# A change to a kernel

A Trainium2 kernel in raw Bass. Each change is traced through the code before it is run; then its result is given, and at the end why.

## The inputs

From the reference program:

~~~python
kernel_name = 'mk_xattn_ffn_d4_seqx_r8_3d54bd'
~~~

The reference program's inputs, by name, type and shape:

~~~text
x: float32 [4, 256, 128]
ctx_1024: float32 [4, 512, 128]
mask_BxS2_bf0: bool [4, 512]
L0_xattn_Wq: float32 [128, 1024]
L0_xattn_bq: float32 [1024]
L0_xattn_Wk: float32 [128, 1024]
L0_xattn_bk: float32 [1024]
L0_xattn_Wv: float32 [128, 1024]
L0_xattn_bv: float32 [1024]
L0_xattn_Wo: float32 [1024, 128]
L0_xattn_bo: float32 [128]
L0_ffn_W_r: float32 [128, 128]
L0_ffn_W_k: float32 [128, 128]
L0_ffn_W_v: float32 [128, 128]
L0_ffn_mu_r: float32 [128]
L0_ffn_mu_k: float32 [128]
L1_xattn_w_query: float32 [128, 16, 64]
L1_xattn_b_query: float32 [16, 1, 64]
L1_xattn_w_value: float32 [128, 16, 64]
L1_xattn_b_value: float32 [16, 1, 64]
L1_xattn_w_key: float32 [128, 16, 64]
L1_xattn_b_key: float32 [16, 1, 64]
L1_xattn_w_projection: float32 [16, 128, 64]
L1_xattn_b_projection: float32 [1, 128]
L1_ffn_g_info: float32 [12, 2, 128]
L1_ffn_W_qkv: float32 [128, 384]
L1_ffn_W_proj: float32 [128, 128]
L1_ffn_b_proj: float32 [128]
L2_ffn_enc_W: float32 [128, 256]
L2_ffn_enc_b: float32 [256]
L2_ffn_s2c_W: float32 [256, 64]
L2_ffn_s2c_b: float32 [64]
L2_ffn_rW1: float32 [64, 64]
L2_ffn_rb1: float32 [64]
L2_ffn_rW2: float32 [64, 8]
L2_ffn_rb2: float32 [8]
L2_ffn_We1: float32 [8, 64, 128]
L2_ffn_be1: float32 [8, 128]
L2_ffn_We2: float32 [8, 128, 64]
L2_ffn_be2: float32 [8, 64]
L2_ffn_c2s_W: float32 [64, 256]
L2_ffn_c2s_b: float32 [256]
L2_ffn_dec_W: float32 [256, 128]
L2_ffn_dec_b: float32 [128]
L2_ffn_ln_g: float32 [128]
L2_ffn_ln_b: float32 [128]
L3_xattn_Wq: float32 [128, 128]
L3_xattn_bq: float32 [128]
L3_xattn_Wk: float32 [128, 128]
L3_xattn_bk: float32 [128]
L3_xattn_Wv: float32 [128, 128]
L3_xattn_bv: float32 [128]
L3_xattn_Wo: float32 [128, 128]
L3_xattn_bo: float32 [128]
L3_ffn_Wg: float32 [128, 8]
L3_ffn_bg: float32 [8]
L3_ffn_W1: float32 [8, 128, 128]
L3_ffn_b1: float32 [8, 128]
L3_ffn_W2: float32 [8, 128, 128]
L3_ffn_b2: float32 [8, 128]
~~~

## The kernel

This version passes the check below. Parts that the changes do not touch are left out, as marked.

~~~python
from contextlib import ExitStack
import concourse.bass as bass
from concourse import mybir
F32 = mybir.dt.float32
BF16 = mybir.dt.bfloat16
U8 = mybir.dt.uint8
U32 = mybir.dt.uint32
ALU = mybir.AluOpType
ACT = mybir.ActivationFunctionType
AX = mybir.AxisListType
ds = bass.ds
P = 128
D = 128
B, L, S2 = 4, 256, 512
TILES = B * L // P
QT = L // P
BIG = 1e30
HALFBANK, BANK = 256, 512
# ... lines 19 to 37 left out
C_ROW = 1181
C_EXIT = 1213
C_ZERO = 1217
C_SENT = 1218
C_STOP = 1219
# ... lines 43 to 49 stand in the diff
SCALE8 = float(D8) ** -0.5
class Kit:
    def __init__(self, nc, stack):
        self.nc, self.stack = nc, stack
        self.local = None
        self.stage_done = self.sem("stage_done")
    def sb(self, name, shape, dt=F32):
        return self.stack.enter_context(self.nc.sbuf_tensor(name, shape, dt))
    def lb(self, name, shape, dt=F32):
        return self.local.enter_context(self.nc.sbuf_tensor(name, shape, dt))
# ... lines 60 to 64 left out
class LayerNorm:
    TPS = (6, 7)
    def __init__(self, k):
        self.k = k
        self.stats = k.sb("ln_stats", [P, TILES, 6])
        self.mv = k.sb("ln_mv", [P, TILES, 2])
        self.std = k.sb("ln_std", [P, TILES])
        self.rstd = k.sb("ln_rstd", [P, TILES])
        self.half = k.sb("ln_minus_half", [P, P])
        self.s_half = k.sem("minus_half_set")
        self.s_stats = k.sem("ln_stats_done")
        self.s_mv = k.sem("ln_mean_var_done")
        self.s_std, self.s_prime = k.sem("ln_std_done"), k.sem("ln_root_primed")
        self.s_rstd = k.sem("ln_rstd_done")
        self.s_y = k.sem("ln_y_done")
        self.s_tps = k.sem("ln_transposed")
        self.s_yT = k.sem("ln_yT_done")
    def scalar_prime(self, act):
        act.activation(self.std[:, 0:1], self.half[:, 0:1], ACT.Sqrt, scale=-1.0).then_inc(self.s_prime, 1)
    def scalar_std(self, act, n):
        act.wait_ge(self.s_prime, n + 1)
        act.wait_ge(self.s_mv, TILES * (n + 1))
        act.activation(self.std[:, :], self.mv[:, :, 1], ACT.Sqrt, bias=self.k.cst[:, C_EPS:C_EPS + 1]).then_inc(self.s_std, 1)
# ... lines 88 to 93 left out
    def vector_norm(self, v, n, src, dst):
        v.wait_ge(self.s_std, n + 1)
        v.reciprocal(self.rstd[:, :], self.std[:, :]).then_inc(self.s_rstd, 1)
        v.wait_ge(self.s_rstd, n + 1)
        v.wait_ge(self.s_mv, TILES * (n + 1))
        for t in range(TILES):
            v.tensor_scalar(dst[:, t, :], src[:, t, :], self.mv[:, t, 0:1], self.rstd[:, t:t + 1],
                            ALU.subtract, ALU.mult).then_inc(self.s_y, 1)
# ... lines 102 to 116 left out
        self.probs = k.lb("wide_probs", [P, QT, 2, S2])
# ... lines 118 to 134 left out
class WideAttention:
    PAIRS, R, HD = B * 8, 8, 64
    S = ((0, 1), (2, 3))
    T, G = (4, 5), (6, 7)
# ... lines 139 to 187 left out
    def tensor(self, pe):
        k, w, PS, ident = self.k, self.w, self.k.PS, self.k.ident
        n_kt = self.most // P
        def product(u):
            kind, n = u
            b, r, bank = n // 8, n % 8, PS[:, self.bank(u), :]
            at = self.uses.index(u)
# ... lines 195 to 234 left out
        def scores(n, qt):
# ... lines 236 to 238 left out
            for h in range(2):
                rows = slice(64 * h, 64 * h + 64)
# ... lines 241 to 275 left out
    def vector(self, v):
        k, w, PS = self.k, self.w, self.k.PS
# ... lines 278 to 287 left out
        def maximum(n, qt):
            v.wait_ge(self.w.sc, 2 * (self.n0 + n) + qt + 1)
            v.tensor_reduce(w.nmax[:, (2 * n + qt) % 4, :], PS[:, self.S[qt][0]:self.S[qt][1] + 1, 0:self.keys(qt)], AX.X, ALU.max,
                            negate=True).then_inc(self.w.mx, 1)
# ... lines 292 to 346 left out
        w, PS = self.w, self.k.PS
# ... lines 348 to 396 left out
        self.loaded, self.w_ps, self.w_sb = s("mix_loaded"), s("mix_w_turned"), s("mix_w_ready")
        self.mixed, self.own = s("mix_mixed"), s("mix_vector")
# ... lines 399 to 406 left out
        PS = self.k.PS
# ... lines 408 to 430 left out
        PS = self.k.PS
# ... lines 432 to 436 left out
        yT = self.k.yT[:, :].rearrange("p (b l) -> p b l", b=B)
# ... lines 438 to 456 left out
        PS = self.k.PS
# ... lines 458 to 463 left out
class NarrowAttention:
    S, T, O, G = (0, 1), (2, 3), (4, 5), (6, 7)
    EXTRA = 2 * D8
    ROWS = EXTRA + 3
# ... lines 468 to 485 left out
        self.loaded, self.padded, self.zeroed = s(n + "weights_loaded"), s(n + "weights_padded"), s(n + "zeroed")
# ... lines 487 to 504 left out
        use = lambda kind, i, n: [(kind, i, n)] if 0 <= n < B else []
# ... lines 506 to 572 left out
    def load(self, sp, wq, wk, wv, wo, bo, bq=None, bk=None, bv=None, mask=None, g=None):
# ... lines 574 to 613 left out
        for rows in (self.clsx.rearrange("p t d -> p (t d)"), self.nmax[:, :, :, :, :].rearrange("p q t g e -> p (q t g e)")):
# ... lines 615 to 618 left out
        for rows in (self.qreg[:, :, :, :].rearrange("p b t m -> p (b t m)"), self.v[:, :, :].rearrange("p b c -> p (b c)")):
            act.copy(rows, zero.to_broadcast((P, rows.shape[1]))).then_inc(self.rows_set, 1)
        act.wait_ge(self.rows_set, 5)
        ones = self.v[:, :, D8::32]
        act.activation(ones, zero.unsqueeze(1).to_broadcast((P, 2, ones.shape[2])), ACT.Copy, bias=1.0).then_inc(self.rows_set, 1)
    def vector_find(self, v):
        cst, x = self.k.cst, self.k.x
# ... lines 626 to 680 left out
    def vector_padding(self, v):
        cst = self.k.cst
        v.wait_ge(self.loaded, self.n_loads)
        for bias, one in ((self.bqp, C_QONE), (self.bkp, C_KONE)):
            v.tensor_tensor(bias[:, :], bias[:, :], cst[:, one:one + 1].to_broadcast((P, 2)), ALU.add).then_inc(self.cls_sb, 1)
        v.tensor_scalar(self.ck[:, :], self.mask[:, :].bitcast(U8), -BIG, None, ALU.mult).then_inc(self.cls_sb, 1)
# ... lines 687 to 691 left out
        PS, cst, x = self.k.PS, self.k.cst, self.k.x
# ... lines 693 to 836 left out
        bank = self.k.PS[:, self.bank(("k", i, b)) if b >= self.first_batches() else self.first_keys(i, b), :]
# ... lines 838 to 843 left out
        PS = self.k.PS
# ... lines 845 to 923 left out
        bank = self.free(pe, ("q", 0, b))
# ... lines 925 to 934 left out
        first = b < self.first_batches()
        bank = self.k.PS[:, self.first_keys(i, b), :] if first else self.free(pe, ("k", i, b))
# ... lines 937 to 942 left out
        at = self.uses.index(u)
# ... lines 944 to 948 left out
        PS = self.k.PS
# ... lines 950 to 960 left out
        first = [PS[:, self.first_keys(i, 0), 0:L] for i in range(2)]
# ... lines 962 to 985 left out
        k, PS, cst, ident = self.k, self.k.PS, self.k.cst, self.k.ident
        pe.wait_ge(k.ln.s_yT, self.yT_in)
        rows = lambda g: slice(32 * g, 32 * g + self.ROWS)
# ... lines 989 to 1180 left out
class Warping:
    LANES, E, H, HAND = 16, 32, 128, 2
    SLOTS = H + HAND * (LANES - 1)
    ROW = E + 2
    FAR, STEEP, EXIT = 1e18, 2.0 ** 60, 1000.0
    KEY_CUTS = tuple(range(0, 145, 16)) + (152, SLOTS)
    CELL_CUTS = (0, 8) + tuple(range(16, 145, 16)) + (SLOTS,)
    def __init__(self, k, norm):
        self.yT_in = 2 * (norm + 1)
        self.k = k
        E, SLOTS, LANES, ROW = self.E, self.SLOTS, self.LANES, self.ROW
# ... lines 1192 to 1196 left out
        self.ones = k.lb("w_ones", [P, E])
# ... lines 1198 to 1209 left out
        self.gated = k.lb("w_gated_keys", [P, 2, E + 1])
# ... lines 1211 to 1222 left out
        self.product, self.d2_done, self.dist_done, self.root_done = s("w_products"), s("w_d2_done"), s("w_clamped"), s("w_root_done")
# ... lines 1224 to 1229 left out
        self.after = {}
# ... lines 1231 to 1249 left out
    def pool_ones(self, pool):
        pool.memset(self.ones[:, :], 1.0).then_inc(self.filled, 1)
    def scalar_fill(self, act):
        act.copy(self.ctxTr[:, :, :].rearrange("p b s -> p (b s)"), self.k.ctxT[:, :, :].rearrange("p b s -> p (b s)")[:, ::-1]).then_inc(self.filled, 1)
        ident, zero = self.k.ident, self.k.cst[:, C_EXIT + 4:C_EXIT + 5]
# ... lines 1255 to 1259 left out
    def tensor_distances(self, pe):
        PS, k, E, H = self.k.PS, self.k, self.E, self.H
        pe.wait_ge(k.ln.s_yT, self.yT_in)
        for h in range(8):
# ... lines 1264 to 1271 left out
            for i in range(4):
                p = 4 * (h % 4) + i
                for b in range(B):
                    if h < 4:
                        rows, cols = k.ctxT[:, b, E * p:E * p + E], k.yT[:, b * L:b * L + H]
                    else:
                        rows, cols = self.ctxTr[:, B - 1 - b, E * p:E * p + E], k.yT[:, b * L + H:b * L + L]
                    mm = pe.matmul(PS[32 * b:32 * b + 32, h % 4, i * H:i * H + H], rows, cols, start=True, stop=True)
            mm.then_inc(self.product, 1)
    def tensor_keys(self, pe):
        PS, R, E, ident = self.k.PS, self.R, self.E, self.k.ident
# ... lines 1283 to 1309 left out
    def tensor_cells(self, pe):
        PS, E = self.k.PS, self.E
        first = len(self.KEY_CUTS) - 1
# ... lines 1313 to 1318 left out
    def tensor_expand(self, pe):
        PS, H = self.k.PS, self.H
        pe.wait_ge(self.mt_done, 2)
        for side, context in ((1, self.ctxR), (0, self.k.ctxP)):
            for p in range(self.LANES):
                first = self.HAND * p
# ... lines 1325 to 1340 left out
        PS, E, signs, cst = self.k.PS, self.E, self.signs, self.k.cst
# ... lines 1342 to 1359 left out
    def scalar_cells(self, act):
        PS, E, G, signs, cst = self.k.PS, self.E, self.G, self.signs, self.k.cst
        first = len(self.KEY_CUTS) - 1
# ... lines 1363 to 1373 left out
        PS, k, LANES = self.k.PS, self.k, self.LANES
# ... lines 1375 to 1400 left out
        E, HAND, SLOTS, R, Dz, Mn, after = self.E, self.HAND, self.SLOTS, self.R, self.Dz, self.Mn, self.after
# ... lines 1402 to 1423 left out
    def vector_cross(self, v):
        E, SLOTS, H, R, G, cst, n = self.E, self.SLOTS, self.H, self.R, self.G, self.k.cst, self.SLOTS - self.H + 1
        side, gap, total, at = (self.fin[:, i, 1:E + 1] for i in range(4))
# ... lines 1427 to 1433 left out
        last, before = self.fin[:, 2, 1:E + 1], self.fin[:, 2, 0:E]
# ... lines 1435 to 1445 left out
        v.tensor_reduce(self.least[:, 1:2], side, AX.X, ALU.max).then_inc(self.cross, 1)
# ... lines 1447 to 1450 left out
        v.tensor_reduce(self.best[:, 0:1], self.least_T[:, 0, :], AX.X, ALU.min).then_inc(self.cross, 1)
        v.wait_ge(self.cross, 15)
        v.scalar_tensor_tensor(total, self.least_T[:, 0, :], self.best[:, 0:1], self.least_T[:, 1, :], ALU.is_equal, ALU.mult).then_inc(self.cross, 1)
        v.wait_ge(self.cross, 16)
        v.tensor_reduce(self.best[:, 1:2], total, AX.X, ALU.max).then_inc(self.cross, 1)
# ... lines 1456 to 1458 left out
        v.tensor_scalar(G[:, SLOTS, 1:E + 1], side, 2 * self.EXIT, None, ALU.mult).then_inc(self.cross, 1)
        v.wait_ge(self.cross, 19)
    def vector_backward(self, v):
        E, HAND, SLOTS, G, gated, after = self.E, self.HAND, self.SLOTS, self.G, self.gated, self.after
        below = list(range(1, 32)) + [0]
        v.wait_ge(self.keyed, len(self.KEY_CUTS) - 1)
        for s in reversed(range(SLOTS)):
            if s < SLOTS - 1:
                v.wait_ge(self.back, after["found", s + 1])
            v.scalar_tensor_tensor(gated[:, s % 2, 1:], G[:, s + 1, 1:E + 1], self.EXIT + 0.5, self.key[:, s, :], ALU.is_gt, ALU.mult).then_inc(self.back, 1)
            if HAND - 1 <= s <= SLOTS - 2:
                v.stream_shuffle(G[:, s + 1 - HAND, E + 1:], G[:, s + 1, 0:1], mask=below).then_inc(self.back, 1)
            v.wait_ge(self.back, after["gate", s])
            v.tensor_tensor_scan(G[:, s, 0:E + 1][:, ::-1], self.step[:, :], gated[:, s % 2, :][:, ::-1], G[:, s, E + 1:], ALU.add, ALU.max).then_inc(self.back, 1)
    def vector_expand(self, v):
        cuts = (self.SLOTS, 96, 0)
        for n, (b, a) in enumerate(zip(cuts, cuts[1:])):
            v.wait_ge(self.keyed, len(self.KEY_CUTS) - 1 + self.CELL_CUTS[::-1].index(a))
            v.transpose(self.MT[:, a:b, :].rearrange("p s l -> p (s l)"), self.MH[:, a:b, :].rearrange("p s e -> p (s e)")).then_inc(self.mt_done, 1)
        x, PS = self.k.x, self.k.PS
        v.wait_ge(self.product, 10)
        v.tensor_tensor(x[:, 0::2, :], x[:, 0::2, :], PS[:, 4:8, 0:D], ALU.add)
        v.wait_ge(self.product, 11)
# ... lines 1482 to 1636 stand in the diff
        def done(ins):
            nonlocal n
            ins.then_inc(self.by_v, 1)
# ... lines 1640 to 1669 stand in the diff
        own()
        done(v.reciprocal(self.row[:, :], self.row[:, :]))
        own()
        done(v.tensor_tensor(self.w[:, :, :], self.top[:, :, 0:2], self.row[:, :].unsqueeze(2).to_broadcast((P, TILES, 2)), ALU.mult))
        own()
        for i in range(2):
            done(v.tensor_tensor(self.gates[:, i, :, :], self.k.cst[:, C_IOTA:C_IOTA + NE].unsqueeze(1).to_broadcast((P, TILES, NE)),
                                 by_e(self.atf[:, :, i]), ALU.is_equal))
        own()
# ... lines 1679 to 1714 stand in the diff
        self.yT_in = 2 * (norm + 1)
        self.k = k
        NE = self.NE
        self.wg, self.bg = k.sb("top_wg", [P, NE]), k.sb("top_bg", [P, NE])
        self.w1, self.b1 = k.sb("top_w1", [P, NE, P]), k.sb("top_b1", [P, NE])
        self.w2, self.b2 = k.sb("top_w2", [P, NE, D]), k.sb("top_b2", [NE, D])
        s = k.sem
        self.loaded = s("top_loaded")
        self.product = s("top_product")
        self.by_v, self.by_a = s("top_vector"), s("top_scalar")
    def place(self):
        k, NE = self.k, self.NE
        self.p = k.lb("top_p", [P, TILES, NE])
        self.row = k.lb("top_row", [P, TILES])
        self.top = k.lb("top_top", [P, TILES, 8])
        self.at = k.lb("top_at", [P, TILES, 8], U32)
# ... lines 1731 to 1735 left out
    def load(self, q, Wg, bg, W1, b1, W2, b2):
        pairs = [(self.wg[:, :], Wg), (self.bg[:, :], bg.unsqueeze(0).to_broadcast((P, self.NE))), (self.w1[:, :, :], W1.rearrange("e h i -> h e i")),
                 (self.b1[:, :], b1.rearrange("e i -> i e")), (self.w2[:, :, :], W2.rearrange("e i h -> i e h")), (self.b2[:, :], b2)]
        for dst, src in pairs:
            q.dma_start(dst, src).then_inc(self.loaded, 16)
        self.n_loads = 16 * len(pairs)
    V_OH = 6 + 2 * TILES + 2
    STEPS = 16
# ... lines 1744 to 1750 left out
    def tensor(self, pe):
        PS, k, NE = self.k.PS, self.k, self.NE
# ... lines 1753 to 1757 left out
        half = lambda f: slice(f * BANK, f * BANK + BANK)
# ... lines 1759 to 1787 left out
    def scalar(self, act):
        PS = self.k.PS
# ... lines 1790 to 1792 left out
        for i in range(self.STEPS):
            act.wait_ge(self.product, self.p_hidden(i))
            act.activation(self.h[:, i % 8, (i // 8) * BANK:(i // 8) * BANK + BANK], PS[:, (3, 6)[i % 2], :], ACT.Gelu,
                           bias=self.b1[:, i % 8:i % 8 + 1]).then_inc(self.by_a, 1)
    def vector(self, v):
        PS, NE = self.k.PS, self.NE
        n = 0
        def done(ins):
            nonlocal n
            ins.then_inc(self.by_v, 1)
            n += 1
        def own():
            v.wait_ge(self.by_v, n)
        by_e = lambda a: a.unsqueeze(2).to_broadcast((P, TILES, NE))
# ... lines 1807 to 1845 left out
def build(nc, a, cst_d, out):
    with ExitStack() as stack:
        k = Kit(nc, stack)
        k.PS = stack.enter_context(nc.psum_tensor("PS", [P, 8, BANK], F32))
        k.cst = k.sb("constants", [P, C_END])
        k.ident = k.cst[:, C_ID:C_ID + P]
        k.x = k.sb("x", [P, TILES, D])
        k.y = k.sb("y", [P, TILES, D])
        k.yT = k.sb("yT", [P, B * L])
# ... lines 1855 to 1857 left out
        k.identb = k.sb("ident_bf16", [P, P], BF16)
        k.trib = k.sb("triangle_bf16", [P, P], BF16)
        k.classb = k.sb("classes_bf16", [3, P], BF16)
        k.ln = LayerNorm(k)
# ... lines 1862 to 1865 left out
        l2f = SpikingMoE(k, 5)
        l3x = NarrowAttention(k, "l3x", 6, by_class=False)
# ... lines 1868 to 1897 left out
        def _(sp):
            sp.dma_start(k.x[:, :, :], a["x"].rearrange("b (t p) d -> p (b t) d", p=P)).then_inc(x_in, 16)
            sp.dma_start(k.cst[:, :], cst_d).then_inc(cst_in, 16)
            ctx = a["ctx_1024"]
            sp.dma_start(ctx_nat[:, :, :], ctx.rearrange("b (t p) d -> p (b t) d", p=P)).then_inc(ctx_in, 16)
# ... lines 1903 to 1906 left out
            bias = lambda n: a["L1_xattn_" + n].rearrange("n o h -> (n o h)")
            l1x.load_qk(sp, wide("w_query"), wide("w_key"), bias("b_query"), bias("b_key"))
            l1x.load_vo(sp, wide("w_value"), bias("b_value"), a["L1_xattn_b_projection"].rearrange("o d -> (o d)"), a["L1_xattn_w_projection"])
            for b in range(B):
                sp.dma_start(k.ctxP[32 * b:32 * b + 32, :, :], ctx[b].rearrange("(p e) d -> e p d", e=32)).then_inc(ctxP_in, 16)
# ... lines 1912 to 1917 left out
            sp.wait_ge(k.stage_done, 4 * 8)
            sp.dma_start(out.rearrange("b (t p) d -> p (b t) d", p=P), k.x[:, :, :]).then_inc(out_done, 16)
            sp.wait_ge(out_done, 16)
        @block.gpsimd
        def _(pool):
            ln = k.ln
            pool.memset(ln.half[:, :], -0.5).then_inc(ln.s_half, 1)
            l3x.pool_zero(pool)
            pool.wait_ge(cst_in, 16)
            pool.tensor_copy(k.identb[:, :], k.ident).then_inc(cast_done, 1)
# ... lines 1928 to 1930 left out
            k.meet(pool, 0)
            k.meet(pool, 1)
            l1f.pool_pad(pool)
            k.meet(pool, 2)
# ... lines 1935 to 1941 stand in the diff
            k.meet(pool, 6)
            k.meet(pool, 7)
        @block.tensor
        def _(pe):
# ... lines 1946 to 1948 left out
            for t in range(B * S2 // P):
                mm = pe.transpose(k.PS[:, t // 4, (t % 4) * P:(t % 4) * P + P], ctx_nat[:, t, :], k.ident)
# ... lines 1951 to 2054 left out
        def _(v):
            ln, x, y = k.ln, k.x, k.y
            v.wait_ge(x_in, 16)
            def norm(n, src=x):
                ln.vector_stats(v, n, src)
                ln.vector_norm(v, n, src, y)
                v.wait_ge(ln.s_y, TILES * (n + 1))
# ... lines 2062 to 2075 left out
            norm(4)
            l2x.vector_distances(v)
            l2x.vector_forward(v)
            l2x.vector_cross(v)
            l2x.vector_backward(v)
# ... lines 2081 to 2091 stand in the diff
            l3x.vector(v)
            k.meet(v, 6)
            norm(8)
            l3f.vector(v)
            k.meet(v, 7)
def constants():
    import numpy as np
    c = np.zeros((P, C_END), dtype=np.float32)
# ... lines 2100 to 2109 left out
    for lane in range(32):
        row, mine = 32 * (lane % 16) + np.arange(32), p % 32 == lane
# ... lines 2112 to 2118 left out
    for row in range(3):
# ... lines 2120 to 2123 left out
    for half in range(2):
        mine = (p % 32 // D8 == half) | (p % 32 // 2 == D8)
        c[mine, C_MASK + half] = SCALE8
        for g in range(4):
            c[mine & (p // 32 == g), C_OWN + 4 * half + g] = SCALE8
    for t in range(4):
        for g in range(4):
            head = 8 * (t // 2) + 2 * g + t % 2
            for i in range(REG):
                row = 32 * t + REG * g + i
                c[row, C_DIAG + D8 * head:C_DIAG + D8 * head + D8] = 1.0
# ... lines 2135 to 2140 stand in the diff
    import concourse.bacc as bacc
    from concourse.bass_utils import run_bass_kernel_spmd
    nc = bacc.Bacc("TRN2", target_bir_lowering=False, num_devices=1)
    arrays, args = {}, {}
    for name, value in inputs.items():
        a = np.ascontiguousarray(value)
        if a.dtype == np.bool_:
            a = a.view(np.uint32)
# ... lines 2149 to 2151 left out
    cst = nc.dram_tensor("constants_dram", arrays["constants_dram"].shape, F32, kind="ExternalInput").ap()
# ... lines 2153 to 2156 left out
~~~

## The check

Each version is built for the chip and then run in the instruction-level simulator with its race detector on. The run must end, and the outputs must be finite and agree with the reference within bounds. A version can fail by a data race, a semaphore race, a deadlock, NaN or inf, wrong values, a read of memory that it has not written, or a refusal by the build. The simulator fills memory that was never written with NaN and refuses most reads of bytes that still belong to an earlier tile.

## Change 1, to the kernel above

~~~diff
--- before.py
+++ after.py
@@ -43,7 +43,8 @@
 C_OTHER = 1220
 C_ROUND = 1221
 C_EPS = 1349
-C_END = 1350
+C_SEL = 1350
+C_END = 1358
 REG = 5
 HEADS8, D8 = 16, 8
 HALF8 = HEADS8 // 2 * D8
@@ -1482,155 +1483,226 @@
         v.tensor_tensor(x[:, 1::2, :], x[:, 1::2, :], PS[:, 0, :].rearrange("p (b d) -> p b d", b=B), ALU.add)
 class SpikingMoE:
     NE, M, H = 8, 64, 256
+    STEPS, AHEAD = 8, 5
+    ACC, GATE = (7, 0), (5, 6)
+    HID = ((1, 2), (3, 4))
+    C2S, DEC = ((1, 2), (4, 1)), ((3, 3), (2, 5))
     def __init__(self, k, norm):
         self.norm = norm
         self.k = k
         NE, M, H = self.NE, self.M, self.H
         self.enc_w, self.enc_b = k.sb("moe_enc_w", [P, H]), k.sb("moe_enc_b", [P, 2])
-        self.s2c_w, self.s2c_b = k.sb("moe_s2c_w", [P, 2, M]), k.sb("moe_s2c_b", [M, 1])
-        self.r1_w, self.r1_b = k.sb("moe_router1_w", [M, 64]), k.sb("moe_router1_b", [64, 1])
-        self.r2_w, self.r2_b = k.sb("moe_router2_w", [64, NE]), k.sb("moe_router2_b", [P, NE])
-        self.e1_w, self.e1_b = k.sb("moe_e1_w", [M, NE, P]), k.sb("moe_e1_b", [P, NE])
-        self.e2_w, self.e2_b = k.sb("moe_e2_w", [P, NE, M]), k.sb("moe_e2_b", [NE, M])
-        self.c2s_w, self.c2s_b = k.sb("moe_c2s_w", [M, H]), k.sb("moe_c2s_b", [P, 2])
-        self.dec_w, self.dec_b = k.sb("moe_dec_w", [P, 2, D]), k.sb("moe_dec_b", [1, D])
+        self.s2c_w, self.s2c_b = k.sb("moe_s2c_w", [P, 2, 2, M]), k.sb("moe_s2c_b", [P, 1])
+        self.r1_w, self.r1_b = k.sb("moe_router1_w", [P, 64]), k.sb("moe_router1_b", [P, 1])
+        self.r2_w, self.r2_b = k.sb("moe_router2_w", [P, NE]), k.sb("moe_router2_b", [P, NE])
+        self.e1_w, self.e1_b = k.sb("moe_e1_w", [P, NE // 2, P]), k.sb("moe_e1_b", [P, NE])
+        self.e2_w, self.e2_b = k.sb("moe_e2_w", [P, NE, M]), k.sb("moe_e2_b", [3 * NE, M])
+        self.c2s_w, self.c2s_b = k.sb("moe_c2s_w", [P, H]), k.sb("moe_c2s_b", [P, 2])
+        self.dec_w, self.dec_b = k.sb("moe_dec_w", [P, 2, D]), k.sb("moe_dec_b", [P, D])
         self.ln_g, self.ln_b = k.sb("moe_ln_g", [P, D]), k.sb("moe_ln_b", [P, D])
         s = k.sem
         self.loaded = s("moe_loaded")
         self.product = s("moe_product")
         self.by_v, self.by_a = s("moe_vector"), s("moe_scalar")
-        self.ones_set = s("moe_ones_set")
-        self.P_ENC, self.P_CONT, self.P_R1, self.P_R2 = 0, 4, 6, 8
-        self.P_E1 = self.P_R2 + 1
-        self.P_GT = self.P_E1 + 16
-        self.P_B2 = self.P_GT + 1
-        self.P_E2 = self.P_B2 + 1
-        self.P_OFT = self.P_E2 + TILES
-        self.P_C2S = self.P_OFT + 2
-        self.P_DEC = self.P_C2S + 4
+        self.sel_set, self.bias_parts = s("moe_selector_set"), s("moe_bias_parts")
+        self.shifted = s("moe_x_shifted")
+        halves = [(f, c) for f in range(2) for c in range(2)]
+        order = [("enc",) + fc for fc in halves] + [("cont", f) for f in range(2)] + ["r1", "r2"]
+        order += [("e1", i) for i in range(self.AHEAD)] + ["gates_turned"]
+        for i in range(self.STEPS):
+            order += [("gate", i, 0), ("gate", i, 1)]
+            order += [("e1", i + self.AHEAD)] if i + self.AHEAD < self.STEPS else []
+            order += [("e2", i - 1)] if i else []
+            order += [("c2s", 0, 0), ("c2s", 0, 1)] if i == 5 else [("dec", 0, 0), ("dec", 0, 1)] if i == 6 else []
+        order += [("e2", 7), ("c2s", 1, 0), ("c2s", 1, 1), ("dec", 1, 0), ("dec", 1, 1)]
+        self.p = {name: n + 1 for n, name in enumerate(order)}
+        order = [("enc",) + fc for fc in halves] + ["tanh", "exp"] + [("relu", i, j) for i in range(self.AHEAD) for j in range(2)]
+        order += ["gates"] + [("relu", i, j) for i in range(self.AHEAD, self.STEPS) for j in range(2)]
+        order += [("of", 0), ("sp", 0, 0), ("sp", 0, 1), ("y", 0, 0), ("of", 1), ("sp", 1, 0), ("sp", 1, 1), ("y", 1, 0), ("y", 1, 1)]
+        self.a = {name: n + 1 for n, name in enumerate(order)}
     def place(self):
         k, NE, M = self.k, self.NE, self.M
-        self.ones = k.lb("moe_ones", [1, P])
+        self.sel = k.lb("moe_selector", [3 * NE, NE, P], BF16)
+        self.e2_parts = k.lb("moe_e2_b_parts", [3 * NE, 3, M], BF16)
+        self.e2_rest = k.lb("moe_e2_b_rest", [3 * NE, M])
         self.encT = k.lb("moe_encT", [P, 2, B * L])
-        self.contT = k.lb("moe_contT", [M, B * L])
-        self.tanhT = k.lb("moe_tanhT", [64, B * L])
-        self.p = k.lb("moe_p", [P, TILES, NE])
+        self.contT = k.lb("moe_contT", [P, B * L])
+        self.tanhT = k.lb("moe_tanhT", [P, BANK])
+        self.probs = k.lb("moe_p", [P, TILES, NE])
         self.row = k.lb("moe_row", [P, TILES])
         self.top = k.lb("moe_top", [P, TILES, 8])
         self.at = k.lb("moe_top_at", [P, TILES, 8], U32)
         self.atf = k.lb("moe_top_at_float", [P, TILES, 2])
         self.w = k.lb("moe_w", [P, TILES, 2])
         self.gates = k.lb("moe_gates", [P, 2, TILES, NE])
-        self.gT = k.lb("moe_gatesT", [NE, B * L])
+        self.parts = k.lb("moe_gate_parts", [P, TILES, 3, NE], BF16)
+        self.gT = k.lb("moe_gatesT", [3 * NE, B * L], BF16)
         self.hT = k.lb("moe_hT", [P, NE, B * L])
-        self.gated = k.lb("moe_gated", [P, 2, NE, M])
-        self.of = k.lb("moe_of", [P, TILES, M])
-        self.ofT = k.lb("moe_ofT", [M, B * L])
+        self.ofT = k.lb("moe_ofT", [P, B * L])
         self.spT = k.lb("moe_spT", [P, 2, B * L])
     def load(self, q, enc_W, enc_b, s2c_W, s2c_b, rW1, rb1, rW2, rb2, We1, be1, We2, be2, c2s_W, c2s_b, dec_W, dec_b, ln_g, ln_b):
         halves = lambda b: b.rearrange("(c p) -> p c", p=P)
-        pairs = [(self.enc_w[:, :], enc_W), (self.enc_b[:, :], halves(enc_b)), (self.s2c_w[:, :, :], s2c_W.rearrange("(c p) m -> p c m", p=P)),
-                 (self.s2c_b[:, :], s2c_b.unsqueeze(1)), (self.r1_w[:, :], rW1), (self.r1_b[:, :], rb1.unsqueeze(1)), (self.r2_w[:, :], rW2),
-                 (self.r2_b[:, :], rb2.unsqueeze(0).to_broadcast((P, self.NE))), (self.e1_w[:, :, :], We1.rearrange("e m h -> m e h")),
+        over = lambda b: b.unsqueeze(0).to_broadcast((P, b.shape[0]))
+        pairs = [(self.enc_w[:, :], enc_W), (self.enc_b[:, :], halves(enc_b)), (self.r2_b[:, :], over(rb2)),
                  (self.e1_b[:, :], be1.rearrange("e h -> h e")), (self.e2_w[:, :, :], We2.rearrange("e h m -> h e m")),
-                 (self.e2_b[:, :], be2), (self.c2s_w[:, :], c2s_W), (self.c2s_b[:, :], halves(c2s_b)),
-                 (self.dec_w[:, :, :], dec_W.rearrange("(c p) d -> p c d", p=P)), (self.dec_b[:, :], dec_b.unsqueeze(0)),
-                 (self.ln_g[:, :], ln_g.unsqueeze(0).to_broadcast((P, D))), (self.ln_b[:, :], ln_b.unsqueeze(0).to_broadcast((P, D)))]
+                 (self.c2s_b[:, :], halves(c2s_b)), (self.dec_w[:, :, :], dec_W.rearrange("(c p) d -> p c d", p=P)),
+                 (self.dec_b[:, :], over(dec_b)), (self.ln_g[:, :], over(ln_g)), (self.ln_b[:, :], over(ln_b))]
+        for h in range(2):
+            rows = slice(64 * h, 64 * h + 64)
+            pairs += [(self.s2c_w[:, :, h, :], s2c_W.rearrange("(c p) m -> p c m", p=P)), (self.s2c_b[rows, :], s2c_b.unsqueeze(1)),
+                      (self.r1_w[rows, :], rW1), (self.r1_b[rows, :], rb1.unsqueeze(1)), (self.r2_w[rows, :], rW2),
+                      (self.e1_w[rows, :, :], We1.rearrange("(p h) m x -> h m p x", h=2)[h]), (self.c2s_w[rows, :], c2s_W)]
+        for i in range(3):
+            pairs += [(self.e2_b[i * self.NE:(i + 1) * self.NE, :], be2)]
         for dst, src in pairs:
             q.dma_start(dst, src).then_inc(self.loaded, 16)
         self.n_loads = 16 * len(pairs)
-    def pool_ones(self, pool):
-        pool.memset(self.ones[:, :], 1.0).then_inc(self.ones_set, 1)
     def tensor(self, pe):
         PS, k, NE, M = self.k.PS, self.k, self.NE, self.M
+        half = lambda f: slice(f * BANK, f * BANK + BANK)
+        rows = lambda h: slice(64 * h, 64 * h + 64)
         pe.wait_ge(self.loaded, self.n_loads)
         for f in range(2):
             pe.wait_ge(k.ln.s_yT, 2 * self.norm + f + 1)
             for c in range(2):
-                pe.matmul(PS[:, 2 * f + c, :], self.enc_w[:, c * P:c * P + P], k.yT[:, f * BANK:f * BANK + BANK],
-                          start=True, stop=True).then_inc(self.product, 1)
+                pe.matmul(PS[:, 2 * f + c, :], self.enc_w[:, c * P:c * P + P], k.yT[:, half(f)], start=True, stop=True).then_inc(self.product, 1)
         for f in range(2):
-            pe.wait_ge(self.by_a, 2 * f + 2)
+            pe.wait_ge(self.by_a, self.a["enc", f, 1])
             for c in range(2):
-                mm = pe.matmul(PS[0:M, 4 + f, :], self.s2c_w[:, c, :], self.encT[:, c, f * BANK:f * BANK + BANK], start=(c == 0), stop=(c == 1))
+                mm = pe.matmul(PS[:, 4 + f, :], self.s2c_w[:, c, :, :].rearrange("p h m -> p (h m)"), self.encT[:, c, half(f)],
+                               start=(c == 0), stop=(c == 1))
             mm.then_inc(self.product, 1)
         for f in range(2):
             pe.wait_ge(self.by_v, f + 1)
-            pe.matmul(PS[0:64, 6 + f, :], self.r1_w[:, :], self.contT[:, f * BANK:f * BANK + BANK], start=True, stop=True).then_inc(self.product, 1)
-        pe.wait_ge(self.by_a, 6)
+            mm = pe.matmul(PS[rows(f), 6, :], self.r1_w[rows(f), :], self.contT[rows(f), half(f)], start=True, stop=True)
+        mm.then_inc(self.product, 1)
+        pe.wait_ge(self.by_a, self.a["tanh"])
+        for t in range(4):
+            for f in range(2):
+                mm = pe.matmul(PS[:, self.ACC[1 - f], t * NE:t * NE + NE], self.tanhT[rows(f), t * P:t * P + P], self.r2_w[rows(f), :],
+                               start=True, stop=True)
+        mm.then_inc(self.product, 1)
+        def hidden(i):
+            f, p = i // 4, i % 4
+            if i >= 2:
+                pe.wait_ge(self.by_a, self.a["relu", i - 2, 1])
+            for j in range(2):
+                mm = pe.matmul(PS[:, self.HID[i % 2][j], :], self.e1_w[rows(j), p, :], self.contT[rows(j), half(f)], start=True, stop=True)
+            mm.then_inc(self.product, 1)
+        def gate(i):
+            f, p = i // 4, i % 4
+            for j in range(2):
+                if i:
+                    pe.wait_ge(self.by_v, self.gated(i - 1, j))
+                pe.matmul(PS[:, self.GATE[j], :], self.sel[:, 2 * p + j, :], self.gT[:, half(f)], start=True, stop=True).then_inc(self.product, 1)
+        def second(i):
+            f, p = i // 4, i % 4
+            for j in range(2):
+                pe.wait_ge(self.by_v, self.gated(i, j))
+                mm = pe.matmul(PS[rows(j), self.ACC[f], :], self.e2_w[:, 2 * p + j, :], self.hT[:, 2 * p + j, half(f)],
+                               start=(j == 1 and p == 0), stop=(p == 3))
+            mm.then_inc(self.product, 1)
+        def to_spikes(f):
+            pe.wait_ge(self.by_a, self.a["of", f])
+            if f:
+                pe.wait_ge(self.by_v, self.V_OF)
+            for c in range(2):
+                pe.matmul(PS[:, self.C2S[f][c], :], self.c2s_w[:, c * P:c * P + P], self.ofT[:, half(f)], start=True, stop=True).then_inc(self.product, 1)
+        def decode(f):
+            pe.wait_ge(self.by_a, self.a["sp", f, 1])
+            for t in range(4):
+                for c in range(2):
+                    mm = pe.matmul(PS[:, self.DEC[f][t // 2], t * P:t * P + P], self.spT[:, c, (4 * f + t) * P:(4 * f + t + 1) * P],
+                                   self.dec_w[:, c, :], start=(c == 0), stop=(c == 1))
+                if t % 2:
+                    mm.then_inc(self.product, 1)
+        pe.wait_ge(self.by_v, 3)
+        for i in range(self.AHEAD):
+            hidden(i)
+        pe.wait_ge(self.by_v, self.V_PARTS)
         for t in range(TILES):
-            mm = pe.matmul(PS[:, 0, t * NE:t * NE + NE], self.tanhT[:, t * P:t * P + P], self.r2_w[:, :], start=True, stop=True)
+            mm = pe.matmul(PS[0:3 * NE, self.GATE[t // 4], (t % 4) * P:(t % 4) * P + P],
+                           self.parts[:, t, :, :].rearrange("p i e -> p (i e)"), k.identb[:, :], start=True, stop=True)
         mm.then_inc(self.product, 1)
-        for i in range(16):
-            e, f = i // 2, i % 2
-            if i >= 4:
-                if f:
-                    pe.wait_ge(self.by_v, self.V_E1 + (i - 4) // 2 + 1)
-                else:
-                    pe.wait_ge(self.by_a, 7 + (i - 4) // 2 + 1)
-            pe.matmul(PS[:, 1 + i % 4, :], self.e1_w[:, e, :], self.contT[:, f * BANK:f * BANK + BANK], start=True, stop=True).then_inc(self.product, 1)
-        for t in range(TILES):
-            mm = pe.transpose(PS[0:NE, 6 + t // 4, (t % 4) * P:(t % 4) * P + P], self.gates[:, 0, t, :], k.ident)
-        mm.then_inc(self.product, 1)
-        pe.wait_ge(self.by_a, 16)
-        for t in range(TILES):
-            mm = pe.matmul(PS[:, 7, t * M:t * M + M], self.gT[:, t * P:t * P + P], self.e2_b[:, :], start=True, stop=True)
-        mm.then_inc(self.product, 1)
-        pe.wait_ge(self.by_v, self.V_E1 + 8)
-        pe.wait_ge(self.ones_set, 1)
-        for t in range(TILES):
-            if t >= 2:
-                pe.wait_ge(self.by_v, self.V_E2 + 2 * (t - 2) + (t - 2) // 4 + 1)
-            bank = PS[:, 5 + t % 2, :]
-            for e in range(NE):
-                mm = pe.matmul(bank[:, e * M:e * M + M], self.hT[:, e, t * P:t * P + P], self.e2_w[:, e, :], start=True, stop=True)
-            mm.then_inc(self.product, 1)
+        pe.wait_ge(self.by_a, self.a["gates"])
+        pe.wait_ge(self.by_v, self.V_PARTS + 1)
+        pe.wait_ge(self.sel_set, 1)
+        pe.wait_ge(self.bias_parts, 5)
         for f in range(2):
-            pe.wait_ge(self.by_v, self.V_E2 + 9 * (f + 1))
-            for t in range(4 * f, 4 * f + 4):
-                mm = pe.transpose(PS[0:M, 1 + f, (t % 4) * P:(t % 4) * P + P], self.of[:, t, :], k.ident)
-            mm.then_inc(self.product, 1)
-        for f in range(2):
-            pe.wait_ge(self.by_v, self.V_OFT + f + 1)
-            for c in range(2):
-                pe.matmul(PS[:, (3, 4, 5, 6)[2 * f + c], :], self.c2s_w[:, c * P:c * P + P], self.ofT[:, f * BANK:f * BANK + BANK],
-                          start=True, stop=True).then_inc(self.product, 1)
-        for f in range(2):
-            pe.wait_ge(self.by_a, 16 + 2 * f + 2)
-            for t in range(4 * f, 4 * f + 4):
-                out = PS[:, (7, 0)[f], (t % 4) * P:(t % 4) * P + P]
-                pe.matmul(out, self.ones[:, :], self.dec_b[:, :], start=True, stop=False)
-                for c in range(2):
-                    mm = pe.matmul(out, self.spT[:, c, t * P:t * P + P], self.dec_w[:, c, :], start=False, stop=(c == 1))
-            mm.then_inc(self.product, 1)
-    V_E1 = 2 + 15 + 2 * TILES
-    V_E2 = V_E1 + 8
-    V_OFT = V_E2 + 2 * TILES + 2
+            for i in range(3):
+                pe.matmul(PS[0:M, self.ACC[f], :], self.e2_parts[:, i, :], self.gT[:, half(f)], start=(i == 0), stop=False)
+        for i in range(self.STEPS):
+            gate(i)
+            if i + self.AHEAD < self.STEPS:
+                hidden(i + self.AHEAD)
+            if i:
+                second(i - 1)
+            if i == 5:
+                to_spikes(0)
+            if i == 6:
+                decode(0)
+        second(7)
+        to_spikes(1)
+        decode(1)
+    V_PARTS = 3 + 14 + 2 * TILES + 5
+    V_GATED = V_PARTS + 1
+    V_OF = V_GATED + 2 * 8 + 2
+    V_END = V_OF + 2
+    def gated(self, i, j):
+        return self.V_GATED + 2 * i + j + 1 + (i == 7)
     def scalar(self, act):
         PS, k = self.k.PS, self.k
-        halves = lambda f: slice(f * BANK, f * BANK + BANK)
+        half = lambda f: slice(f * BANK, f * BANK + BANK)
         act.wait_ge(self.loaded, self.n_loads)
+        act.copy(self.sel[:, :, :], k.cst[0:3 * self.NE, C_SEL:C_SEL + self.NE].unsqueeze(2).to_broadcast((3 * self.NE, self.NE, P))).then_inc(self.sel_set, 1)
         for f in range(2):
             for c in range(2):
-                act.wait_ge(self.product, 2 * f + c + 1)
-                act.activation(self.encT[:, c, halves(f)], PS[:, 2 * f + c, :], ACT.Sigmoid, bias=self.enc_b[:, c:c + 1]).then_inc(self.by_a, 1)
-        for f in range(2):
-            act.wait_ge(self.product, self.P_R1 + f + 1)
-            act.activation(self.tanhT[:, halves(f)], PS[0:64, 6 + f, :], ACT.Tanh, bias=self.r1_b[:, 0:1]).then_inc(self.by_a, 1)
+                act.wait_ge(self.product, self.p["enc", f, c])
+                act.activation(self.encT[:, c, half(f)], PS[:, 2 * f + c, :], ACT.Sigmoid, bias=self.enc_b[:, c:c + 1]).then_inc(self.by_a, 1)
+        act.wait_ge(self.product, self.p["r1"])
+        act.activation(self.tanhT[:, :], PS[:, 6, :], ACT.Tanh, bias=self.r1_b[:, 0:1]).then_inc(self.by_a, 1)
         act.wait_ge(self.by_v, 5)
-        act.activation(self.p[:, :, :], self.p[:, :, :], ACT.Exp).then_inc(self.by_a, 1)
-        for i in range(0, 16, 2):
-            act.wait_ge(self.product, self.P_E1 + i + 1)
-            act.activation(self.hT[:, i // 2, halves(0)], PS[:, 1 + i % 4, :], ACT.Relu, bias=self.e1_b[:, i // 2:i // 2 + 1]).then_inc(self.by_a, 1)
-        act.wait_ge(self.product, self.P_GT + 1)
-        act.copy(self.gT[:, :].rearrange("p (f c) -> p f c", f=2), PS[0:self.NE, 6:8, :]).then_inc(self.by_a, 1)
-        for f in range(2):
+        act.activation(self.probs[:, :, :], self.probs[:, :, :], ACT.Exp).then_inc(self.by_a, 1)
+        def relu(i):
+            f, p = i // 4, i % 4
+            act.wait_ge(self.product, self.p["e1", i])
+            for j in range(2):
+                e = 2 * p + j
+                act.activation(self.hT[:, e, half(f)], PS[:, self.HID[i % 2][j], :], ACT.Relu, bias=self.e1_b[:, e:e + 1]).then_inc(self.by_a, 1)
+        def spikes(f):
             for c in range(2):
-                act.wait_ge(self.product, self.P_C2S + 2 * f + c + 1)
-                act.activation(self.spT[:, c, halves(f)], PS[:, (3, 4, 5, 6)[2 * f + c], :], ACT.Sigmoid, bias=self.c2s_b[:, c:c + 1]).then_inc(self.by_a, 1)
-        for f in range(2):
-            act.wait_ge(self.product, self.P_DEC + f + 1)
-            act.activation(k.y[:, 4 * f:4 * f + 4, :], PS[:, (7, 0)[f], :].rearrange("p (t d) -> p t d", t=4), ACT.Sigmoid).then_inc(self.by_a, 1)
+                act.wait_ge(self.product, self.p["c2s", f, c])
+                act.activation(self.spT[:, c, half(f)], PS[:, self.C2S[f][c], :], ACT.Sigmoid, bias=self.c2s_b[:, c:c + 1]).then_inc(self.by_a, 1)
+        for i in range(self.AHEAD):
+            relu(i)
+        act.wait_ge(self.product, self.p["gates_turned"])
+        act.copy(self.gT[:, half(0)], PS[0:3 * self.NE, self.GATE[0], :]).then_inc(self.by_a, 1)
+        for i in range(self.AHEAD, self.STEPS):
+            relu(i)
+        act.wait_ge(self.product, self.p["e2", 3])
+        act.copy(self.ofT[:, half(0)], PS[:, self.ACC[0], :]).then_inc(self.by_a, 1)
+        spikes(0)
+        act.wait_ge(self.by_v, self.V_GATED + 2 * 7 + 1)
+        act.activation(k.y[:, 0:4, :], k.y[:, 0:4, :], ACT.Sigmoid).then_inc(self.by_a, 1)
+        act.wait_ge(self.product, self.p["e2", 7])
+        act.copy(self.ofT[:, BANK:BANK + BANK // 2], PS[:, self.ACC[1], 0:BANK // 2]).then_inc(self.by_a, 1)
+        spikes(1)
+        for i in range(2):
+            act.wait_ge(self.by_v, self.V_OF + i + 1)
+            act.activation(k.y[:, 4 + 2 * i:6 + 2 * i, :], k.y[:, 4 + 2 * i:6 + 2 * i, :], ACT.Sigmoid).then_inc(self.by_a, 1)
+    def vector_early(self, v):
+        parts, rest = self.e2_parts, self.e2_rest
+        v.wait_ge(self.loaded, self.n_loads)
+        v.tensor_copy(parts[:, 0, :], self.e2_b[:, :]).then_inc(self.bias_parts, 1)
+        v.tensor_tensor(self.k.x[:, :, :], self.k.x[:, :, :], self.ln_b[:, :].unsqueeze(1).to_broadcast((P, TILES, D)), ALU.add).then_inc(self.shifted, 1)
+        v.wait_ge(self.bias_parts, 1)
+        v.tensor_tensor(rest[:, :], self.e2_b[:, :], parts[:, 0, :], ALU.subtract).then_inc(self.bias_parts, 1)
+        v.wait_ge(self.bias_parts, 2)
+        v.tensor_copy(parts[:, 1, :], rest[:, :]).then_inc(self.bias_parts, 1)
+        v.wait_ge(self.bias_parts, 3)
+        v.tensor_tensor(rest[:, :], rest[:, :], parts[:, 1, :], ALU.subtract).then_inc(self.bias_parts, 1)
+        v.wait_ge(self.bias_parts, 4)
+        v.tensor_copy(parts[:, 2, :], rest[:, :]).then_inc(self.bias_parts, 1)
     def vector(self, v):
         PS, NE, M = self.k.PS, self.NE, self.M
         n = 0
@@ -1640,30 +1712,30 @@
             n += 1
         def own():
             v.wait_ge(self.by_v, n)
-        v.wait_ge(self.loaded, self.n_loads)
         for f in range(2):
-            v.wait_ge(self.product, self.P_CONT + f + 1)
-            done(v.tensor_scalar(self.contT[:, f * BANK:f * BANK + BANK], PS[0:M, 4 + f, :], self.s2c_b[:, 0:1], None, ALU.add))
+            v.wait_ge(self.product, self.p["cont", f])
+            done(v.tensor_scalar(self.contT[:, f * BANK:f * BANK + BANK], PS[:, 4 + f, :], self.s2c_b[:, 0:1], None, ALU.add))
         by_e = lambda a: a.unsqueeze(2).to_broadcast((P, TILES, NE))
-        v.wait_ge(self.product, self.P_R2 + 1)
-        done(v.tensor_tensor(self.p[:, :, :], PS[:, 0, 0:TILES * NE].rearrange("p (t e) -> p t e", e=NE),
-                             self.r2_b[:, :].unsqueeze(1).to_broadcast((P, TILES, NE)), ALU.add))
-        own()
-        done(v.tensor_reduce(self.row[:, :], self.p[:, :, :], AX.X, ALU.max, negate=True))
-        own()
-        done(v.tensor_tensor(self.p[:, :, :], self.p[:, :, :], by_e(self.row[:, :]), ALU.add))
-        v.wait_ge(self.by_a, 7)
-        done(v.tensor_reduce(self.row[:, :], self.p[:, :, :], AX.X, ALU.add))
+        p = self.probs
+        v.wait_ge(self.product, self.p["r2"])
+        done(v.tensor_tensor(p[:, :, :].rearrange("p (f t) e -> p f t e", f=2), PS[:, self.ACC[1]::self.ACC[0], 0:4 * NE].rearrange("p f (t e) -> p f t e", e=NE),
+                             self.r2_b[:, :].unsqueeze(1).unsqueeze(1).to_broadcast((P, 2, 4, NE)), ALU.add))
+        own()
+        done(v.tensor_reduce(self.row[:, :], p[:, :, :], AX.X, ALU.max, negate=True))
+        own()
+        done(v.tensor_tensor(p[:, :, :], p[:, :, :], by_e(self.row[:, :]), ALU.add))
+        v.wait_ge(self.by_a, self.a["exp"])
+        done(v.tensor_reduce(self.row[:, :], p[:, :, :], AX.X, ALU.add))
         own()
         done(v.reciprocal(self.row[:, :], self.row[:, :]))
         own()
-        done(v.tensor_tensor(self.p[:, :, :], self.p[:, :, :], by_e(self.row[:, :]), ALU.mult))
+        done(v.tensor_tensor(p[:, :, :], p[:, :, :], by_e(self.row[:, :]), ALU.mult))
         own()
         for t in range(TILES):
-            done(v.max(self.top[:, t, :], self.p[:, t, :]))
+            done(v.max(self.top[:, t, :], p[:, t, :]))
         own()
         for t in range(TILES):
-            done(v.max_index(self.at[:, t, :], self.top[:, t, :], self.p[:, t, :]))
+            done(v.max_index(self.at[:, t, :], self.top[:, t, :], p[:, t, :]))
         own()
         done(v.tensor_copy(self.atf[:, :, :], self.at[:, :, 0:2]))
         done(v.tensor_tensor(self.row[:, :], self.top[:, :, 0], self.top[:, :, 1], ALU.add))
@@ -1679,36 +1751,61 @@
         for i in range(2):
             done(v.tensor_tensor(self.gates[:, i, :, :], self.gates[:, i, :, :], by_e(self.w[:, :, i]), ALU.mult))
         own()
-        done(v.tensor_tensor(self.gates[:, 0, :, :], self.gates[:, 0, :, :], self.gates[:, 1, :, :], ALU.add))
-        own()
-        assert n == self.V_E1
-        for i in range(1, 16, 2):
-            v.wait_ge(self.product, self.P_E1 + i + 1)
-            done(v.tensor_scalar(self.hT[:, i // 2, BANK:2 * BANK], PS[:, 1 + i % 4, :], self.e1_b[:, i // 2:i // 2 + 1], 0.0, ALU.add, ALU.max))
-        assert n == self.V_E2
+        gates = self.gates[:, 0, :, :]
+        done(v.tensor_tensor(gates, gates, self.gates[:, 1, :, :], ALU.add))
+        own()
+        done(v.tensor_copy(self.parts[:, :, 0, :], gates))
+        own()
+        done(v.tensor_tensor(gates, gates, self.parts[:, :, 0, :], ALU.subtract))
+        own()
+        done(v.tensor_copy(self.parts[:, :, 1, :], gates))
+        own()
+        done(v.tensor_tensor(gates, gates, self.parts[:, :, 1, :], ALU.subtract))
+        own()
+        done(v.tensor_copy(self.parts[:, :, 2, :], gates))
+        assert n == self.V_PARTS, n
+        v.wait_ge(self.product, self.p["gates_turned"])
+        done(v.tensor_copy(self.gT[:, BANK:2 * BANK], PS[0:3 * NE, self.GATE[1], :]))
+        def decoded(t, bank):
+            done(v.tensor_tensor(self.k.y[:, t:t + 2, :], PS[:, bank, (t % 4) * P:(t % 4) * P + 2 * P].rearrange("p (t d) -> p t d", t=2),
+                                 self.dec_b[:, :].unsqueeze(1).to_broadcast((P, 2, D)), ALU.add))
+        assert n == self.V_GATED
+        for i in range(self.STEPS):
+            if i == 7:
+                v.wait_ge(self.product, self.p["dec", 0, 1])
+                done(v.tensor_tensor(self.k.y[:, 0:4, :], PS[:, self.DEC[0][0], :].rearrange("p (t d) -> p t d", t=4),
+                                     self.dec_b[:, :].unsqueeze(1).to_broadcast((P, 4, D)), ALU.add))
+            f, pair = i // 4, i % 4
+            for j in range(2):
+                h = self.hT[:, 2 * pair + j, f * BANK:f * BANK + BANK]
+                v.wait_ge(self.by_a, self.a["relu", i, j])
+                v.wait_ge(self.product, self.p["gate", i, j])
+                done(v.tensor_tensor(h, h, PS[:, self.GATE[j], :], ALU.mult))
+        v.wait_ge(self.product, self.p["e2", 7])
+        done(v.tensor_copy(self.ofT[:, BANK + BANK // 2:], PS[:, self.ACC[1], BANK // 2:]))
+        assert n == self.V_OF
+        for i in range(2):
+            v.wait_ge(self.product, self.p["dec", 1, i])
+            decoded(4 + 2 * i, self.DEC[1][i])
+    def vector_norm(self, v, n):
+        k, ln = self.k, self.k.ln
         for t in range(TILES):
-            v.wait_ge(self.product, self.P_E2 + t + 1)
-            done(v.tensor_tensor(self.gated[:, t % 2, :, :], PS[:, 5 + t % 2, :].rearrange("p (e m) -> p e m", e=NE),
-                                 self.gates[:, 0, t, :].unsqueeze(2).to_broadcast((P, NE, M)), ALU.mult))
-            own()
-            done(v.tensor_reduce(self.of[:, t, :], self.gated[:, t % 2, :, :].rearrange("p e m -> p m e"), AX.X, ALU.add))
-            if t % 4 == 3:
-                own()
-                half = self.of[:, t - 3:t + 1, :]
-                done(v.tensor_tensor(half, half, PS[:, 7, (t - 3) * M:(t + 1) * M].rearrange("p (t m) -> p t m", t=4), ALU.add))
-        for f in range(2):
-            v.wait_ge(self.product, self.P_OFT + f + 1)
-            done(v.tensor_copy(self.ofT[:, f * BANK:f * BANK + BANK], PS[0:M, 1 + f, :]))
-    def vector_add(self, v):
-        k = self.k
-        tiles = lambda a: a[:, :].unsqueeze(1).to_broadcast((P, TILES, D))
-        first = self.V_OFT + 2
-        v.wait_ge(k.ln.s_y, TILES * (self.norm + 2))
-        v.tensor_tensor(k.y[:, :, :], k.y[:, :, :], tiles(self.ln_g), ALU.mult).then_inc(self.by_v, 1)
-        v.wait_ge(self.by_v, first + 1)
-        v.tensor_tensor(k.y[:, :, :], k.y[:, :, :], tiles(self.ln_b), ALU.add).then_inc(self.by_v, 1)
-        v.wait_ge(self.by_v, first + 2)
-        v.tensor_tensor(k.x[:, :, :], k.x[:, :, :], k.y[:, :, :], ALU.add)
+            if t in (0, 4, 6):
+                v.wait_ge(self.by_a, self.a["y", t // 4, t % 4 // 2])
+            v.bn_stats(ln.stats[:, t, :], k.y[:, t, :]).then_inc(ln.s_stats, 1)
+        for t in range(TILES):
+            v.wait_ge(ln.s_stats, TILES * n + t + 1)
+            v.bn_aggr(ln.mv[:, t, :], ln.stats[:, t, :]).then_inc(ln.s_mv, 1)
+        for t in range(TILES):
+            v.wait_ge(ln.s_mv, TILES * n + t + 1)
+            v.scalar_tensor_tensor(k.y[:, t, :], k.y[:, t, :], ln.mv[:, t, 0:1], self.ln_g[:, :], ALU.subtract, ALU.mult).then_inc(ln.s_y, 1)
+        v.wait_ge(ln.s_std, n + 1)
+        v.reciprocal(ln.rstd[:, :], ln.std[:, :]).then_inc(ln.s_rstd, 1)
+        v.wait_ge(ln.s_rstd, n + 1)
+        v.wait_ge(self.shifted, 1)
+        for t in range(TILES):
+            v.wait_ge(ln.s_y, TILES * n + t + 1)
+            v.scalar_tensor_tensor(k.x[:, t, :], k.y[:, t, :], ln.rstd[:, t:t + 1], k.x[:, t, :], ALU.mult, ALU.add)
 class TopOneMoE:
     NE = 8
     def __init__(self, k, norm):
@@ -1935,7 +2032,6 @@
             k.meet(pool, 3)
             l2x.pool_ones(pool)
             k.meet(pool, 4)
-            l2f.pool_ones(pool)
             l3x.pool_pad(pool)
             l3x.pool_rows(pool)
             k.meet(pool, 5)
@@ -2081,11 +2177,10 @@
             l2x.vector_expand(v)
             k.meet(v, 4)
             norm(5)
+            l2f.vector_early(v)
+            l3x.vector_padding(v)
             l2f.vector(v)
-            l3x.vector_padding(v)
-            v.wait_ge(l2f.by_a, 22)
-            norm(6, y)
-            l2f.vector_add(v)
+            l2f.vector_norm(v, 6)
             k.meet(v, 5)
             norm(7)
             l3x.vector_first(v)
@@ -2135,6 +2230,8 @@
                 c[row, C_SUM + i] = 0.5
     c[:, C_HALF:C_HALF + P] = np.diag(np.where(p < REG, 0.5, 1.0))
     c[0:2, C_ONE:C_ONE + P] = 1.0
+    for i in range(3):
+        c[8 * i:8 * i + 8, C_SEL:C_SEL + 8] = np.eye(8)
     return c
 def kernel(**inputs):
     import numpy as np
~~~

### Trace

1. Hunks in diff order.
- `C_SEL = 1350`, `C_END = 1358`: eight more constant columns.
- `SpikingMoE.__init__`: bank tables `ACC=(7,0)`, `GATE=(5,6)`, `HID`, `C2S`, `DEC`; weights duplicated onto partitions 64..127; semaphores `sel_set`, `bias_parts`, `shifted`; dictionaries `self.p` and `self.a`.
- `place`, `load`: `sel`, `e2_parts`, `parts` and `gT` become bf16; 27 DMAs instead of 17.
- `tensor`, `scalar`, `vector_early`, `vector`, `vector_norm`: new pipeline over all eight banks.
- The pool call `l2f.pool_ones` goes, and the Vector order changes.
- `constants()`: three 8x8 identities at `C_SEL`.

2. Do the `self.p` numbers match the increments? The Tensor queue issues 4 enc, 2 cont, r1, r2, 5 e1 and gates_turned, which is 14. Each step then adds gate 0, gate 1, e1 (i=0..2) and e2 (i>=1). Step 5 appends two c2s increments, and step 6 two dec increments, since `if t % 2` fires at t=1 and t=3. The tail is e2 7, two c2s, two dec. The three bias matmuls per half carry no increment, and the list has no entry for them. The numbers agree.

3. Does `by_v` agree? cont gives 2, the add 3, the maximum 4, the subtraction 5; Exp waits for 5. Sum, reciprocal and product reach 8, eight `max` 16, eight `max_index` 24. Copy and sum reach 26, reciprocal 27, `w` 28, equality masks 30, weighting 32, addition 33. Five split operations reach 38. `V_PARTS = 3+14+16+5 = 38`. The gT copy is 39 = `V_GATED`. `gated(0,0)` is 40; the decode add before step 7 is 54; `gated(7,0)` is 39+14+0+1+1 = 55; `gated(7,1)` is 56; the ofT copy is 57 = `V_OF`. ACT waits for 39+15 = 54 before y[0:4]. All agree.

4. Does `self.a` follow ACT's order? 4 enc, tanh, exp, ten relu, gates, six relu, of 0, two sp, y 0, of 1, two sp, two y. The body of `scalar` issues exactly these; `sel` uses its own semaphore.

5. Is there a cycle? hidden(4) needs relu(2,1), which needs only e1 2. gates_turned needs `by_v` 38, which needs Exp. hidden(7), issued at step 2, needs relu(5,1), available after the gates copy. of 0 needs e2 3, issued at step 4, before `to_spikes(0)` at step 5. The decode add needs dec 0 from step 6, before `second(7)`. No cycle.

6. Bank reuse under Tensor writes.
- hidden(0) on banks 1 and 2, hidden(1) on 3 and 4: `wait_ge(self.by_v, 3)` stands behind enc and cont being read.
- The transposed gates on 5 and 6: `V_PARTS` stands behind tanh's read of bank 6.
- gate(0) waits for both gT copies; gate(i,j) waits for `gated(i-1,j)`.
- C2S[0] on 1 and 2 follows of 0, which follows every relu. DEC[0] on bank 3 follows sp(0,1).
- C2S[1] on 4 and 1 follows of 1 and so sp(0,0). DEC[1] uses 2 and 5; sp(0,1) and gated(7,0) are behind it.
These close.

7. Accumulation. Is a sum lost to a start flag? Bias writes rows 0..63 with start at i=0; `second` continues there with start false. Rows 64..127 start at `j == 1 and p == 0`. These are different quadrants, so by the Trainium skill's page on PSUM one clear does not reach the other. Nothing else writes bank 7 or 0 between. r1's row tiles 0 and 64 write different quadrants of bank 6, while the r2 and e1 row tiles use separate banks.

8. Values. `PS[:, self.ACC[1]::self.ACC[0], ...]` is 0::7, banks 0 and 7, where r2 put halves 0 and 1. The three bf16 parts recover the gates and the bias; `sel` sums the three rows of one expert onto 128 partitions. ofT holds even experts plus bias below and odd experts above; the doubled `c2s_w` sums them. DEC[1]'s columns 0:256 of bank 2 and 256:512 of bank 5 match `decoded(4)` and `decoded(6)`. Layer norm as (y-mean)*g*rstd + (x+b) is unchanged algebra.

9. Legality and first writes. bf16 meets bf16 in the gate and bias matmuls, and each lhsT/rhs pair starts on the same partition. The new four-dimension add has three free dimensions. `probs` replaces the old `self.p` in the printed uses. `e2_parts` is finished at `bias_parts` 5, which Tensor awaits; `sel` at `sel_set` 1. Memory shrinks on balance: `gated` and `of` go, `e1_w` halves.

10. `vector_norm(v, 6)`: `s_stats`, `s_mv` and `s_y` each rise by 8 from 48, and `s_rstd` by 1, as the next norm expects. The x shift follows norm(5)'s `s_y` wait and is awaited by `shifted`. Moving `vector_padding` ahead writes only l3x names; its load schedule is left out.

11. The copy of bank 0 remains. ACT: `act.wait_ge(self.product, self.p["e2", 7])`, then `act.copy(self.ofT[:, BANK:BANK + BANK // 2], PS[:, self.ACC[1], 0:BANK // 2])`. Vector: `v.wait_ge(self.product, self.p["e2", 7])`, then `v.tensor_copy(self.ofT[:, BANK + BANK // 2:], PS[:, self.ACC[1], BANK // 2:])`. `ACC[1]` is 0, so both read bank 0 on all 128 partitions, columns 0..255 and 256..511. Does anything order them? ACT's earlier wait is for `by_v` 54, before Vector's 57. Vector's last ACT wait is relu(7,1), before of 1. Neither waits for the other, and both are released by the same increment.

12. Does it matter that both only read, at disjoint columns? The Trainium skill's page on PSUM states that two engines in one bank and quadrant collide, ScalarE read against VectorE read included, also at disjoint columns, and that colliding reads return wrong data. The SBUF destinations are disjoint, so only the bank is at stake. Everywhere else the change gives each engine its own bank or a wait.

13. Forecast: counts, values, flags and progress close. The one unordered pair is the split read of bank 0 by ACT and Vector after e2 7, present on every schedule because one increment releases both. A PSUM bank conflict is expected to be reported there. The doubt is whether the detector counts two reads of one bank; if it does not, nothing else found here stops the version.

Verdict before the run: it fails with a data race (chance of passing: 45 in 100).

### Result

The version failed with a data race.

~~~text
PsumBankConflict: PSUM bank conflict (core 0): Activation READ(PS) and the earlier DVE READ(PS) both use PSUM bank 0, partitions 0-31, and nothing orders them: the earlier instruction is DVE instruction #2116 and engine Activation is only synchronized with DVE instructions through #2115.
Prior Instruction I-11036 : DVE TensorCopy wait:S[moe_product]>=45 out=[dt.float32@moe_ofT_set+768:[[1024, 128], [1, 256]]] in=[dt.float32@PS_set+256:[[4096, 128], [1, 256]]]  update:S[moe_vector]++1
Current Instruction I-7115 : ACT TensorCopy wait:S[moe_product]>=45 out=[dt.float32@moe_ofT_set+512:[[1024, 128], [1, 256]]] in=[dt.float32@PS_set:[[4096, 128], [1, 256]]]  update:S[moe_scalar]++1
~~~

## Trying a fix

Steps 11 and 12 found it: both copies of bank 0, I-11036 on DVE (`moe_ofT` from column 768) and I-7115 on Activation (from 512), wait only for `moe_product` 45, which is `e2` 7. Vector must also wait for `self.a["of", 1]`, which is 28.

~~~diff
--- before.py
+++ after.py
@@ -1783,4 +1783,5 @@
                 done(v.tensor_tensor(h, h, PS[:, self.GATE[j], :], ALU.mult))
         v.wait_ge(self.product, self.p["e2", 7])
+        v.wait_ge(self.by_a, self.a["of", 1])
         done(v.tensor_copy(self.ofT[:, BANK + BANK // 2:], PS[:, self.ACC[1], BANK // 2:]))
         assert n == self.V_OF
~~~

Vector's read of bank 0 now starts after ACT's read has completed. No count moves. No cycle arises: `of` 1 needs `by_v` 54 and `e2` 7, and Vector has issued everything behind both before this wait; Tensor's `to_spikes(1)` already awaits both copies. The remaining risk is a later fault that this one hid, in `decode(1)`, `vector_norm` or the left-out `k.meet`. The printed waits there close, so a pass is likely. Chance of passing: 83 in 100.

The patched version passed the check.

The run confirms that one wait on `self.a["of", 1]` ends the conflict; the patched version was not run on a chip. The patch cures the fault: ACT reads bank 0 first, then Vector. It keeps the split copy and every count, and gives up the overlap of the two halves. Any order between the two reads would have done. The try names the left-out `k.meet` as a risk; its lines are not printed, so only the passing run speaks for that part.

## Why change 1 failed

The deciding rule comes from the message and from the Trainium skill's PSUM page: two engines in one bank and quadrant conflict unless something orders them, reads against reads and disjoint columns included.

Before the change, Vector alone copied each `ofT` half out of PSUM, so that copy put no two engines on one bank.

A chip would likely meet this fault (not run): one increment releases both reads, and that page measures reads that overlap so raising `PSUM_COLLISION` and mostly returning wrong data.

The trace in hindsight. Steps 11 and 12 decided it.

Step 1 is false in "27 DMAs instead of 17": the old `pairs` list holds 18 entries; the new one has 10 + 14 + 3 = 27. Step 5 is wrong in "needs only e1 2": ACT issues Exp before every relu, so relu(2,1) also stands behind `by_v` 5; of Tensor that count needs only r2, which Tensor issues before any `hidden`, so there is still no cycle.

The other counts recompute, among them `V_PARTS` 38, `V_OF` 57 and e2 7 at 45. Step 13's doubt whether the detector counts two reads of one bank is settled: it does. Step 10 left the l3x load schedule open; the patched version passes with that move kept. The trace named no second fault, and the run showed none.

To carry over. When two engines may access PSUM at once, as in an evacuation split between ScalarE and VectorE, check whether their accesses lie in one bank and quadrant; disjoint columns and read-only access do not make it safe without an order between the engines.
